# A change to a kernel

A Trainium2 kernel in Tile for eight cores. Each change is traced through the code before it is run; then its result is given, and at the end why.

## The inputs

From the reference program:

~~~python
kernel_name = 'mk_seq_preln_d1_jaxref_r4_1765f0'
~~~

The reference program's inputs, by name, type and shape, before any split over the cores:

~~~text
L0_attn_sequence_output: bfloat16 [2, 4096, 256]
L0_attn_Wq: bfloat16 [256, 256]
L0_attn_bq: bfloat16 [256]
L0_attn_Wk: bfloat16 [256, 256]
L0_attn_bk: bfloat16 [256]
L0_attn_Wv: bfloat16 [256, 256]
L0_attn_bv: bfloat16 [256]
L0_ffn_bn_gamma: bfloat16 [256]
L0_ffn_bn_beta: bfloat16 [256]
L0_ffn_w_q: bfloat16 [2048, 256]
L0_ffn_keys_p: bfloat16 [8, 64, 2, 128]
L0_ffn_down: bfloat16 [16384, 256]
L0_ffn_up: bfloat16 [16384, 256]
~~~

## The kernel

This version passes the check below.

~~~python
import numpy as np
import concourse.bass as bass
from concourse import mybir
DT = mybir.dt
A = mybir.AluOpType
F = mybir.ActivationFunctionType
AX = mybir.AxisListType
MAGIC = 12582912.0
P23 = 8388608.0
NP = 128
NE = 16
L1_ACT = (5, 7)
BIAS_A = {'l1s': -194.5, 'l1x': 15.5, 'l1t': 539.0, 'l1e': -86.5, 'l1a': 159.0, 'l1p': 494.5, 'K1': 340.5, 'Q1': 122.0, 'K2': 97.5, 'Q2': -300.5, 'eK1': 359.0, 'eQ1': 205.5, 'eK2': -374.5, 'eQ2': 74.0, 'vp0': 93.0, 'vp2': 480.5, 'vp4': -143.5, 'vp6': 280.5, 've': -364.0, 'xb': 273.5, 'yc': 157.0, 'x2e': -156.5, 'x2c': 242.5, 'wcp': -443.5, 'wce': -30.0, 'he': -421.5, 'hg': 290.0, 'sc': 289.0, 'tt': 405.5, 'ex': 110.0, 'tp': -47.5, 'te': -354.5, 'pv': 381.0, 'ya': -33.0, 'yb': 182.5, 'yg': 48.0, 'x2f': 196.5, 'x2p': -84.5, 'bns': 541.0}
T_A = (293.5, 566.0, -51.0, 382.5, 479.5, 256.5, -110.0, -336.5)
for _n in range(8):
    BIAS_A.update({k + str(_n): T_A[_n] for k in (
        "sc", "tt", "ex", "tp", "te", "pv", "ya", "yb", "yg", "x2f", "x2p", "bns")})
RP = (3, 2, 3, 3)
DIRECT = ((), (), (3, 7), (3, 6))
PM = ((1, 4), (), (2,), (1,))
W = {'O0': -861.0, 'S0': 1301.0, 'U00': -1024.5, 'U01': 381.5, 'O1': -648.5, 'S1': 1722.5, 'U10': 1429.5, 'U11': 1009.0, 'O2': -1419.0, 'S2': 1056.5, 'U20': -171.0, 'U21': -442.5, 'O3': 640.0, 'S3': -457.5, 'U30': 1577.0, 'U31': 1425.5, 'T0': 1322.5, 'T1': 467.0, 'T2': -647.5, 'T3': 147.5, 'T4': 542.5, 'T5': 349.5, 'T6': -942.0, 'T7': -1168.0, 'sa3': -423.0, 'D2': -260.5, 'D1': -581.5, 'sp3': 348.5, 'sp1': 1081.5, 'D0': -255.0, 'sa0': -395.0, 'H': -281.5, 'sd2': 449.0, 'sa1': -518.5, 'sd1': -487.5, 'sd3': 416.5, 'sd0': 1075.0, 'D3': -663.5, 'sa2': 448.0, 'sp2': 147.0, 'sp0': 429.0}
BIAS = {"hp": W.get("H", 0.0)}
for _m in range(4):
    _s = str(_m)
    BIAS.update({k + _s: W.get("O" + _s, 0.0) for k in ("rr", "rm", "pr", "shc", "shp")})
    BIAS.update({k + _s: W.get("D" + _s, 0.0) for k in ("dp", "da", "dd")})
    BIAS.update({k + _s: W.get("S" + _s, 0.0) + W.get(k + _s, 0.0) for k in ("sp", "sa", "sd")})
    BIAS.update({"up%d_%d" % (_m, _q): W.get("U%d%d" % (_m, _q), 0.0) for _q in range(2)})
for _n in range(8):
    BIAS.update({k + str(_n): W.get("T%d" % _n, 0.0) for k in (
        "sim", "pack", "m", "lix", "zz", "tanh", "ec", "th", "t8", "mm", "y8")})
GROUP = [list(range(8))]
def input_shard_spec():
    return {}
def _masks():
    q = np.arange(128)[:, None]
    k = np.arange(132)[None, :]
    base = np.where((k - q >= 0) & (k - q <= 4), 0.0, -1e30).astype(np.float32)
    out = np.zeros((8, 128, 3, 132), np.float32)
    for c in range(8):
        out[c, :, 0] = base
        out[c, :, 1] = base
        out[c, :, 2] = base
        if c % 4 == 0:
            out[c, :, 1, 0:2] = -1e30
        if c % 4 == 3:
            out[c, :, 2, 130:132] = -1e30
    return out.reshape(8 * 128, 3 * 132)
def _eyes():
    out = np.zeros((128, 2, 2, 128), np.float32)
    for h in range(2):
        for q in range(2):
            for t in range(64):
                out[64 * q + t, h, q, 64 * h + t] = 1.0
    return out.reshape(128, 512)
class Unit:
    __slots__ = ("nm", "eng", "dur", "fn", "deps", "acq", "rel", "bias", "rdy")
    def __init__(self, nm, eng, dur, fn, deps, acq, rel, bias, rdy):
        self.nm, self.eng, self.dur, self.fn, self.deps = nm, eng, dur, fn, deps
        self.acq, self.rel, self.bias, self.rdy = acq, rel, bias, rdy
class Plan:
    LAT = 0.12
    def __init__(self):
        self.units = {}
        self.slots = {}
        self.free_at = {}
        self.weights = {}
        self.gate = ("",)
    def add(self, nm, eng, dur, fn, deps=(), acq=None, rel=None, bias=0.0, rdy=0.0):
        kind = nm.rstrip("0123456789_")
        third = nm.rsplit("_", 1)[0]
        if third not in (kind, nm.split("_")[0]):
            bias += self.weights.get(third, 0.0)
        bias += self.weights.get(kind, 0.0) + self.weights.get(nm.split("_")[0], 0.0)
        self.flex = getattr(self, "flex", {})
        if isinstance(eng, dict):
            self.flex[nm] = eng
            dur = min(eng.values())
            eng = min(eng, key=eng.get)
        self.units[nm] = Unit(nm, eng, dur, fn, [d for d in deps], acq, rel, bias, rdy)
    def run(self, nm):
        u = self.units[nm]
        if nm in self.flex:
            u.fn(u.eng)
        else:
            u.fn()
    def left(self, nm):
        t0 = self.start[nm] + self.units[nm].dur
        out = {}
        for k, u in self.units.items():
            out[u.eng] = max(out.get(u.eng, 0.0), self.start[k] + u.dur - t0)
        return out
    def solve(self):
        U = self.units
        for u in U.values():
            u.deps = [d for d in u.deps if d in U]
        succ = {k: [] for k in U}
        for u in U.values():
            for d_ in u.deps:
                succ[d_].append(u.nm)
        seen = {}
        def tail(k):
            stack = [k]
            while stack:
                x = stack[-1]
                todo = [y for y in succ[x] if y not in seen]
                if todo:
                    stack.extend(todo)
                    continue
                stack.pop()
                seen[x] = U[x].dur + max([seen[y] + self.LAT for y in succ[x]], default=0.0)
            return seen[k]
        prio = {k: tail(k) + U[k].bias for k in U}
        nd = {k: len(U[k].deps) for k in U}
        ready_t = {k: U[k].rdy for k in U}
        engs = ["PE", "ACT", "DVE", "POOL", "NET", "LAT"]
        free = {e: self.free_at.get(e, 0.0) for e in engs}
        cand = {e: [] for e in engs}
        ring = {t: [] for t in self.slots}
        done_u = set()
        owner = {}
        for k in U:
            for r in set(U[k].rel if isinstance(U[k].rel, tuple) else ((U[k].rel,) if U[k].rel else ())):
                level, found = [k], []
                while level and not found:
                    level = [x for y in level for x in U[y].deps]
                    found = [x for x in level if U[x].acq == r]
                for x in found:
                    owner.setdefault(x, set()).add(k)
        def room(k):
            t = U[k].acq
            if t is None or len(ring[t]) < self.slots[t]:
                return True
            return owner.get(ring[t][-self.slots[t]], set()) <= done_u and ring[t][-self.slots[t]] in owner
        for k in U:
            if nd[k] == 0:
                for e in self.flex.get(k, (U[k].eng,)):
                    cand[e].append(k)
        events = []
        order = []
        now = 0.0
        self.start = {}
        while len(order) < len(U):
            progress = False
            for e in engs:
                if free[e] > now + 1e-9:
                    continue
                ok = [k for k in cand[e] if ready_t[k] <= now + 1e-9 and room(k)]
                if e == "DVE" and all(z in self.start for z in self.gate):
                    ok = [k for k in ok if k not in self.flex or now + self.flex[k]["DVE"] < self.start.get("net", now) + 1.2]
                if not ok:
                    continue
                k = max(ok, key=lambda z: prio[z])
                if k in self.flex:
                    for e2 in self.flex[k]:
                        cand[e2].remove(k)
                    U[k].eng, U[k].dur = e, self.flex[k][e]
                else:
                    cand[e].remove(k)
                if U[k].acq:
                    ring[U[k].acq].append(k)
                self.start[k] = now
                order.append(k)
                end = now + U[k].dur
                free[e] = end
                events.append((end, k))
                progress = True
            if progress:
                continue
            nxt = [t for t in free.values() if t > now + 1e-9] + [t for t, _ in events if t > now + 1e-9]
            nxt += [ready_t[k] for e in engs for k in cand[e] if ready_t[k] > now + 1e-9]
            assert nxt, "stuck: " + str([(k, U[k].acq) for e in engs for k in cand[e]][:8])
            now = min(nxt)
            done = [x for x in events if x[0] <= now + 1e-9]
            events = [x for x in events if x[0] > now + 1e-9]
            for t, k in done:
                done_u.add(k)
                for y in succ[k]:
                    nd[y] -= 1
                    lat = (0.2 if U[k].eng == "PE" else self.LAT) if y in self.flex or U[y].eng != U[k].eng else 0.03
                    ready_t[y] = max(ready_t[y], t + lat)
                    if nd[y] == 0:
                        for e2 in self.flex.get(y, (U[y].eng,)):
                            cand[e2].append(y)
        self.makespan = max(self.start[k] + U[k].dur for k in U)
        return order
def build_a(pl, f):
    add = pl.add
    nc = f["nc"]
    pl.slots = {"ab": 6, "x1": 4, "s": 3, "pt": 3, "x2": 3}
    pl.weights = BIAS_A
    pl.gate = ["bns%d" % n for n in range(8)]
    EN = {"ACT": nc.scalar, "DVE": nc.vector, "POOL": nc.gpsimd}
    def at(name, *a):
        return lambda: f[name](*a)
    def on(name, *a):
        return lambda e: f[name](*a, EN[e])
    for j in range(2):
        add("wt%d" % j, "PE", 0.3, at("wtp", j), ["id0"], acq="ab", rdy=(0.2, 0.6)[j], bias=50)
        add("we%d" % j, "ACT", 0.48, at("wte", j), ["wt%d" % j], rel="ab", bias=50)
    add("aq", "PE", 0.54, at("wqkp"), ["we0", "we1"], acq="ab", bias=40)
    add("ae", "ACT", 0.48, at("wqke"), ["aq"], rel="ab", bias=40)
    add("up", "PE", 0.2, at("ubp"), ["we0"], acq="ab", rdy=4.2)
    add("ue", "ACT", 0.2, at("ube"), ["up"], rel="ab")
    add("wv", "POOL", 0.55, (lambda: f["wconv"](2, nc.gpsimd)), rdy=1.0)
    add("ey", "POOL", 0.55, at("eyconv"), ["bnpow"])
    add("bq", "POOL", 0.13, at("bconv"), rdy=4.0, bias=20)
    add("id0", "POOL", 0.2, at("idconv"), rdy=-0.3, bias=60)
    add("id", "POOL", 0.2, at("idconv2"), ["id0"], bias=50)
    RDK = 10.4
    RD = (0.1, 0.1, 0.9, 0.9, 2.3, 2.3, 3.1, 3.1, 1.7)
    for n in range(9):
        k = n // 2 if n < 8 else 3
        add("l1s%d" % n, "DVE", 0.34, at("ln1s", n), rdy=RD[n], bias=30)
        if n in L1_ACT:
            add("l1x%d" % n, "ACT", 0.52, at("ln1x", n), ["l1q%d" % k], acq="x1", bias=10)
        else:
            add("l1x%d" % n, "DVE", 0.33, at("ln1x", n), ["l1p%d" % k], acq="x1" if n < 8 else None, bias=10)
        if n < 8:
            add("xb%d" % n, "POOL", 0.66, at("xbv", n), rdy=6.0, bias=-15 - n)
    for k, (lo, hi) in enumerate(((0, 2), (2, 4), (4, 6), (6, 9))):
        add("l1a%d" % k, "DVE", 0.075 * (hi - lo), at("ln1a", lo, hi), ["l1s%d" % n for n in range(lo, hi)], bias=20)
        add("l1p%d" % k, "POOL", 0.45 + 0.18 * (hi - lo), at("ln1p", lo, hi), ["l1a%d" % k], bias=20)
        if any(n in L1_ACT for n in range(lo, hi)):
            add("l1q%d" % k, "DVE", 0.08, at("ln1q", lo, hi), ["l1p%d" % k], bias=40)
    for n in (0, 2, 4, 6):
        add("l1t%d" % n, "PE", 0.3, at("ln1t", n), ["id", "l1x%d" % n, "l1x%d" % (n + 1)], acq="ab", rel=("x1", "x1"), bias=20)
        add("l1e%d" % n, {"ACT": 0.48, "DVE": 0.6}, 0, on("ln1e", n), ["l1t%d" % n], rel="ab", bias=20)
    add("l1t8", "PE", 0.1, at("ln1t", 8), ["l1x8", "id"], acq="ab", bias=20)
    add("l1e8", "DVE", 0.16, at("ln1e", 8, nc.vector), ["l1t8"], rel="ab", bias=20)
    for nm, dp in (("Q1", ("l1e0", "l1e2")), ("Q2", ("l1e4", "l1e6"))):
        for co in range(2):
            z = "%s_%d" % (nm, co)
            add(z, "PE", 0.54, at("proj", nm, co), dp + ("ae",), acq="ab", bias=10)
            add("e" + z, {"ACT": 0.58, "DVE": 0.66}, 0, on("proje", nm, co), [z, "ue"], rel="ab", bias=10)
    for n, dp in ((0, ("l1e0", "l1e8")), (2, ("l1e0", "l1e2")), (4, ("l1e2", "l1e4")), (6, ("l1e4", "l1e6")), (8, ("l1e6", "l1e8"))):
        add("vp%d" % n, "PE", 0.54 if n < 8 else 0.27, at("vproj", n), list(dp) + ["wv"], acq="ab")
        add("ve%d" % n, {"ACT": 0.48, "DVE": 0.6} if n < 8 else {"ACT": 0.26, "DVE": 0.33}, 0, on("vproje", n), ["vp%d" % n], rel="ab")
    for n in range(8):
        s = str(n)
        qk = ["eQ%d_0" % (n // 4 + 1), "eQ%d_1" % (n // 4 + 1)]
        qk += ["l1e%d" % (k // 2 * 2) for k in (n - 1, n, n + 1) if 0 <= k < 8] + (["l1e8"] if n in (0, 7) else [])
        add("sc" + s, "PE", 0.26, at("score", n), qk, acq="ab")
        add("tt" + s, "DVE", 0.24, at("ttr", n), ["sc" + s], acq="s", rel="ab", rdy=4.5)
        add("ex" + s, "ACT", 0.4, at("expf", n), ["tt" + s, "tp%d" % (n - 3)], rel="s")
        add("rc" + s, "DVE", 0.08, at("recip", n), ["ex" + s])
        add("tp" + s, "PE", 0.16, at("ptp", n), ["ex" + s], acq="ab")
        add("te" + s, {"ACT": 0.26, "DVE": 0.33}, 0, on("pte", n), ["tp" + s], acq="pt", rel="ab")
        add("pv" + s, "PE", 0.28, at("pv", n), ["te" + s, "ve%d" % (n // 2 * 2), "ve%d" % ((n + 1) // 2 * 2)], acq="ab", rel="pt")
        add("ya" + s, "DVE", 0.41, at("yadd", n), ["pv" + s, "rc" + s, "xb" + s], rel="ab")
        add("yb" + s, "DVE", 0.34, at("ybn", n), ["ya" + s])
        add("yg" + s, "DVE", 0.08, at("yag", n), ["yb" + s])
        add("yp" + s, "POOL", 0.63, at("ypow", n), ["yg" + s])
        add("yc" + s, "POOL", 0.36, at("ycp", n), ["ya" + s], bias=-20)
        add("x2f" + s, "DVE", 0.33, at("x2f", n), ["yp" + s], acq="x2")
        add("x2p" + s, "PE", 0.27, at("x2p", n), ["x2f" + s], acq="ab", rel="x2")
        add("bns" + s, "DVE", 0.42, at("bns", n), ["x2p" + s] + (["bag"] if n == 7 else []))
        add("x2e" + s, "ACT", 0.26, at("x2e", n), ["x2p" + s, "bns" + s], rel="ab", bias=-5)
        add("x2c" + s, "POOL", 0.48, at("x2c", n), ["x2e" + s], bias=-5)
    add("net", "NET", 1.9, at("exchange"), ["bnm2"] + ["bns%d" % n for n in range(8)])
    add("bnagg", "DVE", 0.5, at("bnagg"), ["net"])
    add("bnpow", "POOL", 0.66, at("bnpow"), ["bnagg"])
    add("bnmul", "DVE", 0.35, at("bnmul"), ["bnpow", "bq"])
    for z, e, dur, lo, hi in (("bx0", "DVE", 0.52, 0, 1), ("bx1", "DVE", 0.8, 1, 4), ("bx2", "POOL", 1.5, 4, 8)):
        add(z, e, dur, (lambda e=e, lo=lo, hi=hi: f["bnx"](EN[e], lo * 128, hi * 128)),
            ["bnmul"] + ["x2c%d" % n for n in range(lo, hi)])
    add("sim0", "PE", 1.05, at("sim0"), ["bx0", "wce00", "wce01", "wce10", "wce11"])
    add("bnm2", "POOL", 0.25, at("bnmid"), ["bag"])
    add("bag", "DVE", 0.24, at("bnpre"), ["bns%d" % n for n in range(7)])
    for c in range(2):
        for q in range(2):
            z = "%d%d" % (c, q)
            add("wcp" + z, "PE", 0.5, at("wcp", c, q), [], acq="ab", rdy=RDK, bias=-40)
            add("wce" + z, {"ACT": 0.48, "DVE": 0.6}, 0, on("wce", c, q), ["wcp" + z], rel="ab", bias=-40)
    last = None
    for c in range(NE):
        add("he%d" % c, "PE", 0.54, at("hep", c), rdy=19.4, deps=["x2c0", "x2c1", "x2c2", "x2c3"], acq="ab", bias=-60 - c)
        add("hg%d" % c, "ACT", 0.48 + (1.28 if c == 0 else 0), at("hee", c),
            ["he%d" % c, "ex7"] + ([last] if last else []), rel="ab", bias=-60 - c)
        last = "hg%d" % c
    names = set(pl.units)
    for u in pl.units.values():
        u.deps = [x for x in u.deps if x in names]
def build(pl, f):
    add = pl.add
    nc = f["nc"]
    pl.slots = {"simp": 1, "big": 2, "uu": 2, "ss": 3}
    pl.weights = BIAS
    def at(name, *a):
        return lambda: f[name](*a)
    hs = ["ha%d" % u for u in range(NE // 2, 32)]
    for u in range(NE // 2, 32):
        add("hp%d" % u, "PE", 1.05, at("h_pe", u), acq="big")
        add("ha%d" % u, "ACT", 0.92, at("h_act", u), ["hp%d" % u], rel="big")
    for n in range(8):
        s = str(n)
        if n:
            add("sim" + s, "PE", 1.05, at("sim", n), ["pack%d" % (n - 1)], acq="simp")
        add("pack" + s, "DVE", 1.14, at("pack", n), ["sim" + s] + ["m%d_%d" % (n - 2, k) for k in range(4)], rel="simp" if n else None)
        for k in range(4):
            add("m%d_%d" % (n, k), "DVE", 0.54, at("max1", n, k), ["pack" + s, "ec%d" % (n - 2), "lix%d" % (n - 2)])
        mx = ["m%d_%d" % (n, k) for k in range(4)]
        add("lix" + s, "DVE", 0.14, at("lixf", n), mx)
        add("zz" + s, "POOL", 0.83, (lambda n=n: f["stair"](f["zz"][n % 3], f["lst"][n % 2])), mx + ["y8%d" % (n - 3)])
        add("tanh" + s, "ACT", 0.23, (lambda n=n: nc.scalar.activation(
            f["th"][n % 3][:], f["zz"][n % 3][:], F.Tanh, scale=0.5)), ["zz" + s])
        add("ec" + s, "POOL", 1.35, at("ecdf", n), ["lix" + s, "zz" + s])
        add("th" + s, "POOL", 0.9, at("thf", n), ["ec" + s, "tanh" + s])
        add("t8" + s, "DVE", 1.05, at("t8f", n), ["zz" + s])
        add("mm" + s, "POOL", 0.5, (lambda n=n: nc.gpsimd.tensor_tensor(
            f["ms"][n % 3][:], f["ms"][n % 3][:], f["ee"][n % 3][:], A.mult)), ["t8" + s, "th" + s])
        add("y8" + s, "DVE", 0.72, at("y8f", n), ["mm" + s, "dp%d" % (n // 2 - 2)])
    for m in range(4):
        s = str(m)
        add("dp" + s, "PE", 0.45, at("dec_pe", m), ["y8%d" % (2 * m), "y8%d" % (2 * m + 1)], acq="uu")
        add("da" + s, "ACT", 0.17, at("dec_act", m), ["dp" + s], rel="uu")
        add("dd" + s, "POOL", 3.31, at("dec_pool", m), ["da" + s])
        prs = ["pr%d_%d_%d" % (m - 1, q, k) for q in range(2) for k in range(4)]
        add("shc" + s, "ACT", 1.92, at("shc", m), ["dd" + s] + ["rr%d_%d" % (m - 1, q) for q in range(4)])
        add("shp%s_0" % s, "ACT", 0.5, at("shp", m, 0), ["dd" + s] + prs)
        for k, dur, pv in ((2, 0.4, 0), (4, 0.6, 2), (8, 1.05, 4)):
            add("shp%s_%d" % (s, k), "ACT", dur, at("shp", m, k), ["shp%s_%d" % (s, pv)])
        for q in range(4):
            wr = ["sp%d_%d" % (m - 2, g) for g in range(8)] + (hs if m == 1 else [])
            add("rr%s_%d" % (s, q), "DVE", 0.335, at("rrow", m, q), ["shc" + s, "rr%s_0" % s if q else ""] + wr)
            if q < RP[m]:
                add("rm%s_%d" % (s, q), "POOL", 2.25, (lambda m=m, q=q: f["rmul"](m, q, nc.gpsimd)), ["rr%s_%d" % (s, q)])
            else:
                add("rm%s_%d" % (s, q), "DVE", 0.6, (lambda m=m, q=q: f["rmul"](m, q, nc.vector)), ["rr%s_%d" % (s, q)])
        for q in range(2):
            for k in range(4):
                add("pr%s_%d_%d" % (s, q, k), "DVE", 0.67, at("prow", m, q, k),
                    ["shp%s_8" % s] + ["sp%d_%d" % (m - 1, q * 4 + g) for g in range(4)])
        for g in range(8):
            z = "%s_%d" % (s, g)
            add("sp" + z, "PE", 0.5, at("s_pe", m, g), ["rm%s_%d" % (s, q) for q in range(4)]
                + ["pr%s_%d_%d" % (s, g // 4, k) for k in range(4)], acq="big")
            lastg = m == 3 and g >= 4
            if lastg:
                direct = g in DIRECT[m]
                if not direct:
                    add("sa" + z, "ACT", 0.92, at("s_act", m, g), ["sp" + z], acq="ss", rel="big")
                for hf in range(2):
                    add("sd%s_%d" % (z, hf), "DVE", 0.62 if direct else 0.34, at("s_half", m, g, hf, direct),
                        [("sp" if direct else "sa") + z] + (["sd%s_0" % z] if hf else []) + hs,
                        rel=("big" if direct else "ss") if hf else None)
            elif g in DIRECT[m]:
                add("sd" + z, "DVE", 1.2, at("s_dir", m, g), ["sp" + z] + hs[:max(0, 16 - NE // 2)] + (hs if m > 1 else []), rel="big")
            else:
                add("sa" + z, "ACT", 0.92, at("s_act", m, g), ["sp" + z], acq="ss", rel="big")
                onp = g in PM[m]
                add("sd" + z, "POOL" if onp else "DVE", 2.3 if onp else 0.6,
                    (lambda m=m, g=g, e=onp: f["s_mul"](m, g, nc.gpsimd if e else nc.vector)),
                    ["sa" + z] + hs[:max(0, 16 - NE // 2)] + (hs if m > 1 else []), rel="ss")
        for q in range(2):
            for k in range(4):
                add("up%s_%d_%d" % (s, q, k), "PE", 1.31 if k == 0 else 1.05, at("up_pe", m, q, k),
                    ["sd%s_%d" % (s, q * 4 + g) + ("_%d" % (k // 2) if m == 3 and q else "") for g in range(4)]
                    + ["up%s_%d_%d" % (s, q, k - 1)],
                    acq="uu" if k == 0 else None)
            add("ua%s_%d" % (s, q), "ACT", 0.26, at("up_act", m, q), ["up%s_%d_3" % (s, q)], rel="uu")
            add("fl%s_%d" % (s, q), "POOL", 0.4, at("flush", m, q), ["ua%s_%d" % (s, q)], bias=8.0)
            add("bc%s_%d" % (s, q), "NET", 1.46, (lambda: None), ["fl%s_%d" % (s, q)])
            add("wt%s_%d" % (s, q), "LAT", 1.5, (lambda: None), ["bc%s_%d" % (s, q)])
            add("st%s_%d" % (s, q), "NET", 1.6, (lambda: None), ["wt%s_%d" % (s, q)])
def kernel(tc, ins, outs):
    nc = tc.nc
    bf, f32, f32r, i32 = DT.bfloat16, DT.float32, DT.float32r, DT.int32
    xin = ins["L0_attn_sequence_output"].rearrange("b s d -> (b s) d")
    out = outs[0].rearrange("b s d -> (b s) d")
    pid = nc.partition_id()
    base = pid * 1024
    c_id = nc.inline_tensor(np.eye(128, dtype=np.float32), name="c_id")
    c_eyes = nc.inline_tensor(_eyes(), name="c_eyes")
    c_mask = nc.inline_tensor(_masks(), name="c_mask")
    def pool(name, bufs=1, side=None):
        return tc.sbuf_pool(name=name, bufs=bufs, side=side, reuse_waits="tile")
    pers_g = pool("pers", side="left")
    pers = pers_g.__enter__()
    psa_g = tc.psum_pool(name="psa", bufs=8, reuse_waits="tile")
    psa = psa_g.__enter__()
    def big():
        return ps.tile([NP, 1024], f32, name="big", tag="big", bufs=2)
    def simp():
        return ps.tile([NP, 1024], f32, name="simp", tag="simp", bufs=1)
    def uu():
        return ps.tile([NP, 512], f32, name="uu", tag="uu", bufs=2)
    idf = pers.tile([NP, NP], f32, name="idf")
    iota = pers.tile([NP, 64], i32, name="iota")
    negh = pers.tile([NP, 16], f32, name="negh")
    ysb = [pers.tile([NP, 256], f32r, name=f"y{n}") for n in range(8)]
    downT = pers.tile([NP, 2, 4096], bf, name="downT", tag="du", bufs=1)
    eyes = pers.tile([NP, 4, NP], f32r, name="eyes")
    x2tb = pers.tile([NP, 2, 1024], bf, name="x2tb")
    wb_g = pool("wb", side="right")
    wb = wb_g.__enter__()
    wc = wb.tile([NP, 2, 1024], f32r, name="wc")
    xn = wb.tile([NP, 2, 1024], f32r, name="xn")
    x2t = xn[:].bitcast(f32)
    bnw = wb.tile([NP, 16], f32, name="bnw")
    vpk = [wb.tile([NP, 16, 64], f32, name=f"vpk{i}") for i in range(2)]
    lst = [wb.tile([NP, 16, 8], f32, name=f"lst{i}") for i in range(2)]
    lix = [wb.tile([NP, 16, 8], f32, name=f"lix{i}") for i in range(2)]
    ecd = [wb.tile([NP, 16, 8], f32, name=f"ecd{i}") for i in range(2)]
    zz = [wb.tile([NP, 8, 20], f32, name=f"zz{i}") for i in range(3)]
    ee = [wb.tile([NP, 8, 20], f32, name=f"ee{i}") for i in range(3)]
    th = [wb.tile([NP, 8, 20], f32, name=f"th{i}") for i in range(3)]
    ms = [wb.tile([NP, 8, 20], f32, name=f"ms{i}") for i in range(3)]
    t8 = [wb.tile([NP, 8, 8], f32, name=f"t8{i}") for i in range(2)]
    y8 = [wb.tile([NP, 2, 8, 8], f32, name=f"y8{m}") for m in range(2)]
    a2_g = pool("a2", side="right")
    a2 = a2_g.__enter__()
    bnst = a2.tile([NP, 2, 7, 6], f32, name="bnst")
    bnpm = a2.tile([NP, 2, 2], f32, name="bnpm")
    bnsd = a2.tile([NP, 2, 9], f32, name="bnsd")
    bnall = a2.tile([NP, 8, 18], f32, name="bnall")
    nc.gpsimd.memset(bnsd[:, :, 0:1], 896.0)
    g0_g = pool("g0", side="left")
    g0 = g0_g.__enter__()
    Gh = [g0.tile([NP, 32, 512], bf, name="g0"), None]
    a1_g = pool("a1", side="left")
    a1 = a1_g.__enter__()
    xr = a2.tile([NP, 8, 256], bf, name="xr")
    xhalo = a2.tile([4, 256], bf, name="xhalo")
    wqkv_b = a1.tile([NP, 3, 2, 256], bf, name="wqkv_b")
    mask = a2.tile([NP, 3, 132], f32, name="mask")
    bqk_b = a2.tile([NP, 4, 2], bf, name="bqk_b")
    bvb = a2.tile([NP, 256], bf, name="bvb")
    wq = a1.tile([NP, 16, 256], bf, name="wq")
    kt8 = a1.tile([NP, 8, NP], bf, name="kt8")
    prev = (pid + 7) % 8
    nxt = (pid + 1) % 8
    nc.scalar.dma_start(out=idf[:], in_=c_id[:, :])
    for j, nm in enumerate(("Wk", "Wq", "Wv")):
        nc.scalar.dma_start(out=wqkv_b[:, j], in_=ins["L0_attn_" + nm].rearrange("(c p) d -> p c d", p=NP))
    for q in range(4):
        nc.sync.dma_start(
            out=xr[:, 2 * q:2 * q + 2, :],
            in_=xin[bass.ds(base + q * 256, 256), :].rearrange("(n p) d -> p n d", p=NP))
        if q == 1:
            nc.sync.dma_start(out=xhalo[0:2, :], in_=xin[bass.ds(prev * 1024 + 1022, 2), :])
            nc.sync.dma_start(out=xhalo[2:4, :], in_=xin[bass.ds(nxt * 1024, 2), :])
    for j, nm in ((1, "L0_attn_bq"), (2, "L0_ffn_bn_gamma"), (3, "L0_ffn_bn_beta")):
        nc.sync.dma_start(out=bqk_b[:, j, :], in_=ins[nm].rearrange("(c p) -> p c", p=NP))
    nc.sync.dma_start(out=mask[:], in_=c_mask[bass.ds(pid * 128, 128), :].rearrange("p (a b) -> p a b", a=3))
    nc.sync.dma_start(out=bvb[:], in_=ins["L0_attn_bv"][:].unsqueeze(0).broadcast_to([NP, 256]))
    nc.sync.dma_start(out=wq[:], in_=ins["L0_ffn_w_q"].rearrange("(g p) d -> p g d", p=NP))
    eyf = a2.tile([NP, 4, NP], f32, name="eyf")
    nc.sync.dma_start(out=eyf[:], in_=c_eyes.rearrange("p (a b) -> p a b", a=4))
    nc.sync.dma_start_transpose(out=kt8[:].rearrange("d h r -> d (h r)").unsqueeze(1),
                                in_=ins["L0_ffn_keys_p"].rearrange("h k p d -> (h k p) d"))
    for q in range(4):
        nc.sync.dma_start_transpose(out=downT[:, :, q * 1024:(q + 1) * 1024],
                                    in_=ins["L0_ffn_down"][q * 1024:(q + 1) * 1024, :])
    zt = a1.tile([NP, 512], bf, name="zt")
    nc.vector.memset(zt[:], 0.0)
    wp = psa.tile([NP, 512], f32, name="wp", tag="ab", bufs=6)
    for _ in range(10):
        nc.tensor.matmul(wp[:], zt[:, 0:128], zt[:], start=True, stop=True)
    nc.gpsimd.memset(negh[:], -0.5)
    negs = pers.tile([NP, 9], f32, name="negs")
    for k in (1, 2, 4, 8):
        nc.gpsimd.memset(negs[:, k:k + 1], -float(k))
    nc.gpsimd.iota(iota[:], [[1, 64]], base=0, channel_multiplier=0)
    x1t = a1.tile([NP, 2, 1032], f32r, name="x1t")
    idr = a2.tile([NP, NP], f32r, name="idr")
    idb = a2.tile([NP, NP], bf, name="idb")
    wT = a1.tile([NP, 2, 2, 256], bf, name="wT")
    wqk = a1.tile([NP, 2, 256], f32r, name="wqk")
    ub = a1.tile([NP, 2], f32, name="ub")
    prb = [a2.tile([NP, 256], f32r, name=f"pr{i}") for i in range(3)]
    for i in range(3):
        nc.vector.memset(prb[i][:, 132:256].bitcast(f32), 0.0)
    wqkv = a1.tile([NP, 3, 2, 256], f32r, name="wqkv")
    bqk = wb.tile([NP, 4, 2], f32, name="bqk")
    st = a2.tile([NP, 9, 6], f32, name="st")
    mv = a2.tile([NP, 9, 2], f32, name="mv")
    ve = a2.tile([NP, 9], f32, name="ve")
    rs = a2.tile([NP, 9], f32, name="rs")
    nc.gpsimd.memset(mv[:], 1.0)
    nmr = a2.tile([NP, 9], f32, name="nmr")
    def a512():
        return psa.tile([NP, 512], f32, name="ab", tag="ab", bufs=6)
    qt = a1.tile([NP, 2, 1024], f32r, name="qt")
    v = a1.tile([NP, 9, 256], f32r, name="v")
    nc.gpsimd.memset(v[:, 8, :].bitcast(f32), 0.0)
    sm = a2.tile([NP, 8, 4], f32, name="sm")
    st2 = a2.tile([NP, 8, 6], f32, name="st2")
    mv2 = a2.tile([NP, 8, 2], f32, name="mv2")
    ve2 = a2.tile([NP, 8], f32, name="ve2")
    rs2 = a2.tile([NP, 8], f32, name="rs2")
    t_ = {}
    def wconv(j, eng):
        (eng.copy if eng is nc.scalar else eng.tensor_copy)(wqkv[:, j], wqkv_b[:, j])
    def bconv():
        nc.gpsimd.tensor_copy(bqk[:, 1:4], bqk_b[:, 1:4])
    def eyconv():
        nc.gpsimd.tensor_copy(eyes[:], eyf[:])
    def idconv():
        nc.gpsimd.tensor_copy(idb[:], idf[:])
    def idconv2():
        nc.gpsimd.tensor_copy(idr[:], idf[:])
    def ln1s(n):
        rows, src = (NP, xr[:, n, :]) if n < 8 else (4, xhalo[:, :])
        nc.vector.bn_stats(st[0:rows, n, :], src)
    def ln1a(lo, hi):
        for n in range(lo, hi):
            rows = NP if n < 8 else 4
            nc.vector.bn_aggr(mv[0:rows, n, :], st[0:rows, n, :])
    def ln1p(lo, hi):
        nc.gpsimd.tensor_scalar(ve[:, lo:hi], mv[:, lo:hi, 1], 1e-5, None, A.add)
        nc.gpsimd.tensor_tensor(rs[:, lo:hi], ve[:, lo:hi], negh[:, 0:hi - lo], A.pow)
    def ln1q(lo, hi):
        nc.vector.scalar_tensor_tensor(nmr[:, lo:hi], mv[:, lo:hi, 0], -1.0, rs[:, lo:hi], A.mult, A.mult)
    def ln1x(n):
        if n < 8:
            x1 = t_["x1", n] = a2.tile([NP, 256], f32r, name="x1", tag="x1", bufs=4)
            if n in L1_ACT:
                nc.scalar.activation(x1[:], xr[:, n, :], F.Identity, bias=nmr[:, n:n + 1], scale=rs[:, n:n + 1])
            else:
                nc.vector.tensor_scalar(x1[:], xr[:, n, :], mv[:, n, 0:1], rs[:, n:n + 1], A.subtract, A.mult)
        else:
            x1 = t_["x1", n] = a2.tile([4, 256], f32r, name="x1h")
            nc.vector.tensor_scalar(x1[:], xhalo[:, :], mv[0:4, 8, 0:1], rs[0:4, 8:9], A.subtract, A.mult)
    def ln1t(n):
        tp = t_["x1p", n] = ar512()
        if n == 8:
            for c in range(2):
                nc.tensor.transpose(tp[:, c * 4:c * 4 + 4], t_["x1", 8][:, c * 128:(c + 1) * 128], idr[0:4, 0:4])
            return
        for k in range(2):
            x1 = t_.pop(("x1", n + k))
            for c in range(2):
                nc.tensor.transpose(tp[:, c * 256 + k * 128:c * 256 + (k + 1) * 128], x1[:, c * 128:(c + 1) * 128], idr[:])
    def copy(eng, dst, src):
        (eng.copy if eng is nc.scalar else eng.tensor_copy)(dst, src)
    def ln1e(n, eng):
        tp = t_.pop(("x1p", n))
        if n == 8:
            hv = tp[:, 0:8].rearrange("p (c t) -> p c t", c=2)
            nc.vector.tensor_copy(x1t[:, :, 0:2], hv[:, :, 0:2])
            nc.vector.tensor_copy(x1t[:, :, 1026:1028], hv[:, :, 2:4])
            return
        copy(eng, x1t[:, :, 2 + n * 128:2 + (n + 2) * 128], tp[:].rearrange("p (c t) -> p c t", c=2))
    def abf():
        return psa.tile([NP, 512], bf, name="abf", tag="ab", bufs=6)
    def wtp(j):
        p = t_["wt", j] = abf()
        for e in range(2):
            for c in range(2):
                nc.tensor.transpose(p[:, e * 256 + c * 128:e * 256 + (c + 1) * 128],
                                    wqkv_b[:, j, c, e * 128:(e + 1) * 128], idb[:])
    def wte(j):
        nc.scalar.copy(wT[:, j], t_.pop(("wt", j))[:].rearrange("p (e d) -> p e d", e=2))
    def wqkp():
        p = t_["wqk"] = a512()
        for c in range(2):
            for e in range(2):
                nc.tensor.matmul(p[:, c * 256:(c + 1) * 256], wT[:, 1, e, c * 128:(c + 1) * 128], wT[:, 0, e, :],
                                 start=e == 0, stop=e == 1)
    def wqke():
        nc.scalar.copy(wqk[:], t_.pop("wqk")[:].rearrange("p (c d) -> p c d", c=2))
    def ubp():
        p = t_["ub"] = a512()
        for c in range(2):
            for e in range(2):
                nc.tensor.matmul(p[:, c:c + 1], wT[:, 0, e, c * 128:(c + 1) * 128], bqk_b[:, 1, e:e + 1],
                                 start=e == 0, stop=e == 1)
    def ube():
        nc.scalar.copy(ub[:], t_.pop("ub")[:, 0:2])
    PROJ = {"Q1": (2, 514), "Q2": (514, 1026)}
    def proj(nm, co):
        lo, hi = PROJ[nm]
        p = t_[nm, co] = a512()
        for ci in range(2):
            nc.tensor.matmul(p[:], wqk[:, ci, co * 128:(co + 1) * 128], x1t[:, ci, lo:hi], start=ci == 0, stop=ci == 1)
    def proje(nm, co, eng):
        lo, hi = PROJ[nm]
        p = t_.pop((nm, co))
        if eng is nc.scalar:
            nc.scalar.activation(qt[:, co, lo - 2:hi - 2], p[:], F.Identity, bias=ub[:, co:co + 1])
        else:
            nc.vector.tensor_scalar(qt[:, co, lo - 2:hi - 2], p[:], ub[:, co:co + 1], None, A.add)
    def ar512():
        return psa.tile([NP, 512], f32r, name="abr", tag="ab", bufs=6)
    def vproj(n):
        p = t_["v", n] = a512()
        rows, cnt = (NP, 2) if n < 8 else (4, 1)
        for k in range(cnt):
            for ci in range(2):
                nc.tensor.matmul(p[0:rows, k * 256:(k + 1) * 256], x1t[:, ci, (n + k) * 128:(n + k) * 128 + rows],
                                 wqkv[:, 2, ci, :], start=ci == 0, stop=ci == 1)
    def vproje(n, eng):
        p = t_.pop(("v", n))
        if n == 8:
            copy(eng, v[0:4, 8, :], p[0:4, 0:256])
        else:
            copy(eng, v[:, n:n + 2, :], p[:].rearrange("p (n d) -> p n d", d=256))
    def score(n):
        sp = t_["sc", n] = a512()
        for ci in range(2):
            nc.tensor.matmul(sp[:, 0:132], qt[:, ci, n * 128:(n + 1) * 128], x1t[:, ci, n * 128:n * 128 + 132],
                             start=ci == 0, stop=ci == 1)
    def ttr(n):
        s = t_["s", n] = a2.tile([NP, 132], f32, name="s", tag="s", bufs=3)
        mi = 1 if n == 0 else (2 if n == 7 else 0)
        nc.vector.tensor_tensor_reduce(s[:], t_.pop(("sc", n))[:, 0:132], mask[:, mi, :], -0.0625, 3e38, A.add, A.min,
                                       accum_out=sm[:, n, 0:1])
    def expf(n):
        nc.scalar.activation(prb[n % 3][:, 0:132], t_.pop(("s", n))[:], F.Exp, bias=sm[:, n, 0:1], scale=-1.0,
                             accum_out=sm[:, n, 1:2])
    def recip(n):
        nc.vector.reciprocal(sm[:, n, 2:3], sm[:, n, 1:2])
    def ptp(n):
        tp = t_["tp", n] = ar512()
        for k in range(2):
            nc.tensor.transpose(tp[:, k * 128:(k + 1) * 128], prb[n % 3][:, k * 128:(k + 1) * 128], idr[:])
    def pte(n, eng):
        pt = t_["pt", n] = a2.tile([NP, 256], f32r, name="pt", tag="pt", bufs=3)
        copy(eng, pt[:], t_.pop(("tp", n))[:, 0:256])
    def pv(n):
        ao = t_["ao", n] = a512()
        pt = t_.pop(("pt", n))
        for k in range(2):
            nc.tensor.matmul(ao[:, 0:256], pt[:, k * 128:(k + 1) * 128], v[:, n + k, :], start=k == 0, stop=k == 1)
    def yadd(n):
        y32 = t_["y", n]
        nc.vector.scalar_tensor_tensor(y32[:], t_.pop(("ao", n))[:, 0:256], sm[:, n, 2:3], y32[:], A.mult, A.add)
    def xbv(n):
        y32 = t_["y", n] = a2.tile([NP, 256], f32, name="y32", tag="y32", bufs=8)
        nc.gpsimd.tensor_tensor(y32[:], xr[:, n, :], bvb[:], A.add)
    def ybn(n):
        nc.vector.bn_stats(st2[:, n, :], t_["y", n][:])
    def yag(n):
        nc.vector.bn_aggr(mv2[:, n, :], st2[:, n, :])
    def ypow(n):
        nc.gpsimd.tensor_scalar(ve2[:, n:n + 1], mv2[:, n, 1:2], 1e-5, None, A.add)
        nc.gpsimd.tensor_tensor(rs2[:, n:n + 1], ve2[:, n:n + 1], negh[:, 0:1], A.pow)
    def ycp(n):
        nc.gpsimd.tensor_copy(ysb[n][:], t_["y", n][:])
    def x2f(n):
        x2 = t_["x2", n] = a2.tile([NP, 256], f32, name="x2", tag="x2", bufs=3)
        nc.vector.tensor_scalar(x2[:], t_["y", n][:], mv2[:, n, 0:1], rs2[:, n:n + 1], A.subtract, A.mult)
    def x2p(n):
        tp2 = t_["x2t", n] = a512()
        x2 = t_.pop(("x2", n))
        for c in range(2):
            nc.tensor.transpose(tp2[:, c * 128:(c + 1) * 128], x2[:, c * 128:(c + 1) * 128], idf[:])
    def x2e(n):
        nc.scalar.copy(x2t[:, :, n * 128:(n + 1) * 128], t_["x2t", n][:, 0:256].rearrange("p (c t) -> p c t", c=2))
    def bns(n):
        for c in range(2):
            nc.vector.bn_stats(bnst[:, c, n, :] if n < 7 else bnsd[:, c, 3:9], t_["x2t", n][:, c * 128:(c + 1) * 128])
    def bnpre():
        for c in range(2):
            nc.vector.bn_aggr(bnpm[:, c, :], bnst[:, c, :, :])
    def bnmid():
        nc.gpsimd.tensor_copy(bnsd[:, :, 1:2], bnpm[:, :, 0:1])
        nc.gpsimd.tensor_scalar(bnsd[:, :, 2:3], bnpm[:, :, 1:2], 896.0, None, A.mult)
    def x2c(n):
        x2d = x2tb[:, :, (n // 2) * 256:(n // 2 + 1) * 256].rearrange("p c (q h t) -> p c h q t", q=2, h=2)
        for c in range(2):
            nc.gpsimd.tensor_copy(x2d[:, c, n % 2], x2t[:, c, n * 128:(n + 1) * 128].rearrange("p (q t) -> p q t", q=2))
    def wcp(c, q):
        p = t_["wc", c, q] = a512()
        for h in range(8):
            nc.tensor.matmul(p[:, h * 64:(h + 1) * 64], wq[:, q * 8 + h, c * 128:(c + 1) * 128],
                             kt8[:, h, :].rearrange("d (k p) -> d p k", p=2)[:, q, :], start=True, stop=True)
    def wce(c, q, eng):
        copy(eng, wc[:, c, q * 512:(q + 1) * 512], t_.pop(("wc", c, q))[:])
    def hep(c):
        p = t_["he", c] = a512()
        for ci in range(2):
            nc.tensor.matmul(p[:], downT[:, ci, c * 128:(c + 1) * 128], x2tb[:, ci, 0:512], start=ci == 0, stop=ci == 1)
    def hee(c):
        nc.scalar.activation(Gh[0][:, c, :], t_.pop(("he", c))[:], F.Gelu)
    def exchange():
        with tc.collective(replica_groups=GROUP, shared_outs=[bnall[:]], sems=1) as cc:
            (recv,) = cc.sems
            inc = cc.remote_dma_broadcast_einops(bnall[:], bnsd[:].rearrange("p a b -> p (a b)"),
                                                 remote_sem=recv, repeat="R p f -> S p R f")
            cc.wait_inc(recv, inc, acquire=[bnall[:]])
    bv4 = bnw[:, 0:4].rearrange("p (c k) -> p k c", k=2)
    def bnagg():
        for c in range(2):
            nc.vector.bn_aggr(bnw[:, 2 * c:2 * c + 2], bnall[:, :, c * 9:(c + 1) * 9])
        nc.vector.tensor_scalar(bnw[:, 4:6], bv4[:, 1, :], 1e-5, None, A.add)
    def bnpow():
        nc.gpsimd.tensor_tensor(bnw[:, 6:8], bnw[:, 4:6], negh[:, 0:2], A.pow)
    def bnmul():
        nc.vector.tensor_tensor(bnw[:, 8:10], bnw[:, 6:8], bqk[:, 2, :], A.mult)
        nc.vector.tensor_tensor(bnw[:, 10:12], bv4[:, 0, :], bnw[:, 8:10], A.mult)
        nc.vector.tensor_tensor(bnw[:, 12:14], bqk[:, 3, :], bnw[:, 10:12], A.subtract)
    def bnx(eng, lo, hi):
        for c in range(2):
            eng.tensor_scalar(xn[:, c, lo:hi], x2t[:, c, lo:hi], bnw[:, 8 + c:9 + c], bnw[:, 12 + c:13 + c], A.mult, A.add)
    simq = {}
    def simmm(p, n):
        for q in range(2):
            for ci in range(2):
                nc.tensor.matmul(p[:, q * 512:(q + 1) * 512], xn[:, ci, n * 128:(n + 1) * 128],
                                 wc[:, ci, q * 512:(q + 1) * 512], start=ci == 0, stop=ci == 1)
    def sim0():
        simq[0] = psa.tile([NP, 1024], f32, name="simp0", tag="simp0", bufs=1)
        simmm(simq[0], 0)
    pa = Plan()
    build_a(pa, locals())
    man = tc.manual_schedule(engines={mybir.EngineType.PE, mybir.EngineType.Activation,
                                      mybir.EngineType.DVE, mybir.EngineType.Pool})
    man.__enter__()
    for nm in pa.solve():
        pa.run(nm)
    man.__exit__(None, None, None)
    a2_g.__exit__(None, None, None)
    a1_g.__exit__(None, None, None)
    gp_g = pool("gp", side="left")
    gp = gp_g.__enter__()
    Gh[1] = gp.tile([NP, 32, 512], bf, name="g1")
    upsb = gp.tile([NP, 32, 256], bf, name="upsb")
    nc.sync.dma_start(out=upsb[:], in_=ins["L0_ffn_up"][0:4096, :].rearrange("(c p) d -> p c d", p=NP))
    hbig = {}
    def h_pe(u):
        q, c = u // 16, u % 16 * 2
        p = hbig[u] = big()
        for k in range(2):
            for ci in range(2):
                nc.tensor.matmul(p[:, k * 512:(k + 1) * 512], downT[:, ci, (c + k) * 128:(c + k + 1) * 128],
                                 x2tb[:, ci, q * 512:(q + 1) * 512], start=ci == 0, stop=ci == 1)
    def h_act(u):
        q, c = u // 16, u % 16 * 2
        nc.scalar.activation(Gh[q][:, c:c + 2, :], hbig.pop(u)[:].rearrange("p (k t) -> p k t", k=2), F.Gelu)
    pl = Plan()
    unit = pl.add
    def sim(n):
        simq[n] = simp()
        simmm(simq[n], n)
    def pack(n):
        nc.vector.scalar_tensor_tensor(
            vpk[n % 2][:].bitcast(i32), simq.pop(n)[:].bitcast(i32).rearrange("p (g k) -> p g k", k=64), -64,
            iota[:].unsqueeze(1).broadcast_to([NP, 16, 64]), A.bitwise_and, A.bitwise_or)
    def max1(n, k):
        for g in range(4 * k, 4 * k + 4):
            nc.vector.max(lst[n % 2][:, g, :], vpk[n % 2][:, g, :])
    def lixf(n):
        nc.vector.tensor_scalar(lix[n % 2][:].bitcast(i32), lst[n % 2][:].bitcast(i32), 63, 0x4B000000,
                                A.bitwise_and, A.bitwise_or)
    def stair(dst, src):
        s0, s1 = src[:, 0:8, :], src[:, 8:16, :]
        nc.gpsimd.tensor_tensor(dst[:, :, 0:8], s0[:, :, 0:1].broadcast_to([NP, 8, 8]), s1, A.add)
        nc.gpsimd.tensor_tensor(dst[:, :, 8:12], s0[:, :, 1:2].broadcast_to([NP, 8, 4]), s1[:, :, 0:4], A.add)
        nc.gpsimd.tensor_tensor(dst[:, :, 12:16].rearrange("p h (a b) -> p h a b", a=2),
                                s0[:, :, 2:4].unsqueeze(3).broadcast_to([NP, 8, 2, 2]),
                                s1[:, :, 0:2].unsqueeze(2).broadcast_to([NP, 8, 2, 2]), A.add)
        nc.gpsimd.tensor_tensor(dst[:, :, 16:20], s0[:, :, 4:8], s1[:, :, 0:1].broadcast_to([NP, 8, 4]), A.add)
    def ecdf(n):
        i, j = n % 2, n % 3
        nc.gpsimd.tensor_scalar(ecd[i][:, 0:8, :], lix[i][:, 0:8, :], -P23, 64.0, A.add, A.mult)
        nc.gpsimd.tensor_scalar(ecd[i][:, 8:16, :], lix[i][:, 8:16, :], -P23 + 1.0, 1.0, A.add, A.mult)
        stair(ee[j], ecd[i])
    def thf(n):
        j = n % 3
        nc.gpsimd.tensor_scalar(th[j][:], th[j][:], 0.25, 0.0, A.mult, A.add)
        nc.gpsimd.tensor_tensor(ee[j][:], ee[j][:], th[j][:], A.add)
    def t8f(n):
        for h in range(8):
            nc.vector.max(t8[n % 2][:, h, :], zz[n % 3][:, h, :])
        nc.vector.tensor_tensor(ms[n % 3][:], zz[n % 3][:], t8[n % 2][:, :, 7:8].broadcast_to([NP, 8, 20]), A.is_ge)
    def y8f(n):
        for h in range(8):
            nc.vector.max(y8[(n // 2) % 2][:, n % 2, h, :], ms[n % 3][:, h, :])
    d_g = pool("dp", side="right")
    d = d_g.__enter__()
    pp = [d.tile([NP, 64, NP], bf, name=f"pp{q}") for q in range(2)]
    st_ = {}
    def dt_(nm, shape, ty, bufs=1):
        return d.tile(shape, ty, name=nm, tag=nm, bufs=bufs)
    def dec_pe(m):
        p = st_["dp", m] = uu()
        nc.tensor.transpose(p[:, 0:128], y8[m % 2][:].rearrange("p a h k -> p (a h k)"), idf[:])
    def dec_act(m):
        y = st_["y", m] = dt_("ybt", [NP, NP], f32, 2)
        nc.scalar.copy(y[:], st_.pop(("dp", m))[:, 0:128])
    def dec_pool(m):
        y = st_.pop(("y", m))
        r, t1_, t2_, dd = (dt_(k, [NP, NP], f32) for k in ("r", "t1", "t2", "dd"))
        wv, pf, cb = st_[m] = tuple(dt_(k, [NP, NP], bf, 4) for k in ("wv", "pf", "cb"))
        g = nc.gpsimd
        g.tensor_scalar(r[:], y[:], MAGIC, MAGIC, A.add, A.subtract)
        g.tensor_scalar(t1_[:], r[:], -64.5, 1.0 / 128, A.add, A.mult)
        g.tensor_scalar(cb[:], t1_[:], MAGIC, MAGIC, A.add, A.subtract)
        g.tensor_scalar(t2_[:], cb[:], -128.0, 0.0, A.mult, A.add)
        g.tensor_tensor(pf[:], t2_[:], r[:], A.add)
        g.tensor_tensor(dd[:], y[:], r[:], A.subtract)
        g.tensor_scalar(wv[:], dd[:], 2.0, 0.5, A.mult, A.add)
    def shc(m):
        wv, pf, cb = st_[m]
        cbs = st_["cbs", m] = dt_("cbs", [NP, 8, NP], bf)
        nc.scalar.copy(cbs[:, 0, :], cb[:])
        for k in (1, 2, 4):
            nc.scalar.activation(cbs[:, k:2 * k, :], cbs[:, 0:k, :], F.Identity, bias=negs[:, k:k + 1])
    def shp(m, k):
        wv, pf, cb = st_[m]
        if k == 0:
            pbs = st_["pbs", m] = dt_("pbs", [NP, NP, 16], bf)
            nc.scalar.copy(pbs[:, :, 0], pf[:])
            k = 1
        pbs = st_["pbs", m]
        nc.scalar.activation(pbs[:, :, k:2 * k], pbs[:, :, 0:k], F.Identity, bias=negs[:, k:k + 1])
    def rrow(m, q):
        if q == 0:
            if m % 2:
                st_["rr", m] = pers.tile([NP, 2, 32, NP], bf, name="rr1", tag="du", bufs=1)[:, 0]
            else:
                st_["rr", m] = dt_("rr", [NP, 32, NP], bf)[:]
        rv = st_["rr", m][:, q * 8:(q + 1) * 8, :]
        nc.vector.tensor_scalar(rv, st_["cbs", m][:], float(q * 8), None, A.is_equal)
    def rmul(m, q, eng):
        rv = st_["rr", m][:, q * 8:(q + 1) * 8, :]
        eng.tensor_tensor(rv, rv, st_[m][0][:].unsqueeze(1).broadcast_to([NP, 8, NP]), A.mult)
    def prow(m, q, k):
        for p0 in (32 * k, 32 * k + 16):
            nc.vector.tensor_scalar(pp[q][:, :, p0:p0 + 16], st_["pbs", m][:, q * 64:(q + 1) * 64, :], float(p0 + 1), None,
                                    A.is_equal)
    def gvw(m, g):
        o = m % 2 * 256 + g // 4 * 128
        return Gh[m // 2][:, :, o:o + 128].rearrange("p c (h t) -> p c h t", h=2)[:, :, :, g % 4 * 16:(g % 4 + 1) * 16]
    def s_pe(m, g):
        rr = st_["rr", m]
        sp = st_["sp", m, g] = big()
        for k in range(16):
            tau = g * 16 + k
            for t in range(2):
                nc.tensor.matmul(sp[:, t * 512 + k * 32:t * 512 + k * 32 + 32],
                                 pp[tau // 64][t * 64:(t + 1) * 64, tau % 64, :],
                                 rr[t * 64:(t + 1) * 64, :, tau], start=True, stop=True)
    def s_act(m, g):
        ss = st_["ss", m, g] = dt_("ss", [NP, 32, 2, 16], bf, 3)
        nc.scalar.copy(ss[:].rearrange("p c h t -> p h t c"),
                       st_.pop(("sp", m, g))[:].rearrange("p (h t c) -> p h t c", h=2, t=16))
    def s_mul(m, g, eng):
        gv = gvw(m, g)
        eng.tensor_tensor(gv, gv, st_.pop(("ss", m, g))[:], A.mult)
    def s_dir(m, g):
        gv = gvw(m, g)
        nc.vector.tensor_tensor(gv, gv, st_.pop(("sp", m, g))[:].rearrange("p (h t c) -> p c h t", h=2, t=16), A.mult)
    def s_half(m, g, hf, direct):
        gv = gvw(m, g)[:, hf * 16:(hf + 1) * 16]
        key = ("sp" if direct else "ss", m, g)
        src = st_[key][:].rearrange("p (h t c) -> p c h t", h=2, t=16) if direct else st_[key][:]
        nc.vector.tensor_tensor(gv, gv, src[:, hf * 16:(hf + 1) * 16], A.mult)
    def up_pe(m, q, k):
        if k == 0:
            u = st_["u", m, q] = uu()
            for h in range(2):
                nc.tensor.matmul(u[:, 0:256], eyes[:, h * 2 + q, :], ysb[2 * m + h][:], start=h == 0, stop=False)
        u = st_["u", m, q]
        o = m % 2 * 256 + q * 128
        for c in range(8 * k, 8 * k + 8):
            nc.tensor.matmul(u[:, 0:256], Gh[m // 2][:, c, o:o + 128], upsb[:, c, :], start=False, stop=c == 31)
    def up_act(m, q):
        ob = st_["ob", m, q] = pers.tile([NP, 256], bf, name="ob", tag="ob", bufs=4)
        nc.scalar.copy(ob[:], st_.pop(("u", m, q))[:, 0:256])
    def flush(m, q):
        land = nc.dram_tensor(f"land{m}{q}", [8, NP, 256], bf)
        with tc.collective(replica_groups=GROUP, shared_outs=[land[:, :, :]], sems=1) as cc:
            (recv,) = cc.sems
            inc = cc.remote_dma_broadcast_einops(land[:, :, :], st_["ob", m, q][:],
                                                 remote_sem=recv, repeat="R p f -> S R p f")
            cc.wait_inc(recv, inc, acquire=[land[:, :, :]])
        tail.append((m, q, land))
    def store(m, q, land):
        ov = out.rearrange("(r m h q t) d -> m h q r t d", r=8, m=4, h=2, q=2)
        for h in range(2):
            nc.sync.dma_start(out=ov[m, h, q], in_=land[:, h * 64:(h + 1) * 64, :])
    tail = []
    psa_g.__exit__(None, None, None)
    psg = tc.psum_pool(name="ps", bufs=3, reuse_waits="tile")
    ps = psg.__enter__()
    pl.free_at = pa.left("sim0")
    build(pl, locals())
    order = pl.solve()
    man = tc.manual_schedule(engines={mybir.EngineType.PE, mybir.EngineType.Activation,
                                      mybir.EngineType.DVE, mybir.EngineType.Pool})
    man.__enter__()
    for nm in order:
        pl.run(nm)
    man.__exit__(None, None, None)
    for arm in tc.Switch({mybir.EngineType.SP: pid}, 8):
        if arm == 0:
            for a in tail:
                store(*a)
    d_g.__exit__(None, None, None)
    gp_g.__exit__(None, None, None)
    g0_g.__exit__(None, None, None)
    psg.__exit__(None, None, None)
    wb_g.__exit__(None, None, None)
    pers_g.__exit__(None, None, None)
~~~

## The check

Each version is built for the chip and then run in the instruction-level simulator with its race detector on. The run must end, and the outputs must be finite and agree with the reference within bounds. A version can fail by a data race, a semaphore race, a deadlock, NaN or inf, wrong values, a read of memory that it has not written, or a refusal by the build. The simulator fills memory that was never written with NaN and refuses most reads of bytes that still belong to an earlier tile. Tile gives a tile its slot at its first write; tiles of one tag take their slots in the order in which the code first writes them, while other ready work may be reordered; a deadlock over slots is found when the kernel is built.

## Change 1, to the kernel above

~~~diff
--- before.py
+++ after.py
@@ -198,6 +198,8 @@
     for j in range(2):
         add("wt%d" % j, "PE", 0.3, at("wtp", j), ["id0"], acq="ab", rdy=(0.2, 0.6)[j], bias=50)
         add("we%d" % j, "ACT", 0.48, at("wte", j), ["wt%d" % j], rel="ab", bias=50)
+    for k in range(2):
+        add("w%d" % k, "PE", 0.45, at("warm", 1), ["aq"], rdy=2.6 + 0.5 * k, bias=-500)
     add("aq", "PE", 0.54, at("wqkp"), ["we0", "we1"], acq="ab", bias=40)
     add("ae", "ACT", 0.48, at("wqke"), ["aq"], rel="ab", bias=40)
     add("up", "PE", 0.2, at("ubp"), ["we0"], acq="ab", rdy=4.2)
@@ -257,7 +259,7 @@
         add("bns" + s, "DVE", 0.42, at("bns", n), ["x2p" + s] + (["bag"] if n == 7 else []))
         add("x2e" + s, "ACT", 0.26, at("x2e", n), ["x2p" + s, "bns" + s], rel="ab", bias=-5)
         add("x2c" + s, "POOL", 0.48, at("x2c", n), ["x2e" + s], bias=-5)
-    add("net", "NET", 1.9, at("exchange"), ["bnm2"] + ["bns%d" % n for n in range(8)])
+    add("net", "NET", 1.6, at("exchange"), ["bnm2"] + ["bns%d" % n for n in range(8)])
     add("bnagg", "DVE", 0.5, at("bnagg"), ["net"])
     add("bnpow", "POOL", 0.66, at("bnpow"), ["bnagg"])
     add("bnmul", "DVE", 0.35, at("bnmul"), ["bnpow", "bq"])
@@ -278,6 +280,8 @@
         add("hg%d" % c, "ACT", 0.48 + (1.28 if c == 0 else 0), at("hee", c),
             ["he%d" % c, "ex7"] + ([last] if last else []), rel="ab", bias=-60 - c)
         last = "hg%d" % c
+    for k in range(6):
+        add("v%d" % k, "PE", 0.44, at("warm", 2), ["he%d" % (NE - 1)], bias=-900)
     names = set(pl.units)
     for u in pl.units.values():
         u.deps = [x for x in u.deps if x in names]
@@ -455,7 +459,7 @@
     zt = a1.tile([NP, 512], bf, name="zt")
     nc.vector.memset(zt[:], 0.0)
     wp = psa.tile([NP, 512], f32, name="wp", tag="ab", bufs=6)
-    for _ in range(10):
+    for _ in range(12):
         nc.tensor.matmul(wp[:], zt[:, 0:128], zt[:], start=True, stop=True)
     nc.gpsimd.memset(negh[:], -0.5)
     negs = pers.tile([NP, 9], f32, name="negs")
@@ -700,6 +704,10 @@
             for ci in range(2):
                 nc.tensor.matmul(p[:, q * 512:(q + 1) * 512], xn[:, ci, n * 128:(n + 1) * 128],
                                  wc[:, ci, q * 512:(q + 1) * 512], start=ci == 0, stop=ci == 1)
+    def warm(k):
+        for _ in range(k):
+            nc.tensor.matmul(warmp[:, 0:512], zt[:, 0:128], zt[:], start=True, stop=True)
+    warmp = psa.tile([NP, 1024], f32, name="warmp", tag="simp0", bufs=1)
     def sim0():
         simq[0] = psa.tile([NP, 1024], f32, name="simp0", tag="simp0", bufs=1)
         simmm(simq[0], 0)
@@ -717,7 +725,7 @@
     gp = gp_g.__enter__()
     Gh[1] = gp.tile([NP, 32, 512], bf, name="g1")
     upsb = gp.tile([NP, 32, 256], bf, name="upsb")
-    nc.sync.dma_start(out=upsb[:], in_=ins["L0_ffn_up"][0:4096, :].rearrange("(c p) d -> p c d", p=NP))
+    nc.scalar.dma_start(out=upsb[:], in_=ins["L0_ffn_up"][0:4096, :].rearrange("(c p) d -> p c d", p=NP))
     hbig = {}
     def h_pe(u):
         q, c = u // 16, u % 16 * 2
~~~

### Trace

**Step 1. The hunks in order.**
- `build_a` gains units `w0`, `w1` on PE. Each calls `warm(1)`, depends on `aq`, has bias -500 and acquires nothing.
- `net` has its modelled duration cut from 1.9 to 1.6.
- Units `v0`..`v5` are added on PE. Each calls `warm(2)`, depends on `he15`, and has bias -900.
- The opening loop on `wp` goes from 10 to 12 matmuls.
- `warm` and `warmp` are added: a [128,1024] f32 PSUM tile, tag `simp0`, bufs=1, the tag that `sim0` uses.
- The `upsb` load moves from `nc.sync` to `nc.scalar`.

**Step 2. Names and operands.** `build_a(pa, locals())` comes after `def warm`, so `f["warm"]` resolves. `warmp` is bound before the plan runs. Unit names `w0` and `v0` collide with no existing unit (`wt0`, `we0`, `wv`, `vp0`, `ve0`). The weight lookups for kinds `w` and `v` find nothing in `BIAS_A`.

The operands are `zt[:, 0:128]` and `zt[:]`, bf16 in SBUF, zeroed by `nc.vector.memset(zt[:], 0.0)`. The output is 512 fp32 columns, one 2 KiB bank, which the Trainium skill's PSUM page gives as the limit of one matmul. All are legal, and every read byte is written first.

**Step 3. PSUM space.** Tag `ab` holds 6 slots of one bank. Tag `simp0` holds one slot of 4096 bytes, two banks. 6 + 2 = 8 banks. `warmp` has the shape of `simp0` and adds no bank.

**Step 4. Can warm-up data reach a result?** `warmp` is never read. `simmm` writes q=0 and q=1, one bank each, with `start=ci == 0`. Each bank's first matmul therefore clears the bits and overwrites, as the PSUM page describes for `first_mm`. Zeros or bits left by `warm` do not enter the sum. `wp` with 12 matmuls overwrites itself, still before any `ab` tile.

**Step 5. One slot, two tiles.** `warmp` takes the slot at its first write, by `w0`. The `simp0` tile is first written in `sim0`, and needs `warmp` released, which depends on every accessor: two from `w`, twelve from `v`. Inside `manual_schedule`, PE keeps the emitted order. Question: can a `v` unit be emitted after `sim0`?

No dependency forbids it: `sim0` lists `["bx0", "wce00", ...]`, no `v`. If one lands later, `sim0` waits for a release that needs a matmul behind it on PE: a deadlock. The order then rests on the times in `solve`.

**Step 6. The `w` units.** They need `aq` and times 2.6 and 3.1. At priority near -500 they yield to any ready unit other than the `v` units. PE has idle time while LN1 arrives (`RD` reaches 3.1), long before `sim0`. They sit safely early.

**Step 7. When does `he15` run?** Let T be the end of `ex7`. `hg0` needs `ex7` and costs 1.76; each later `hg` costs 0.48 plus 0.03. The `hg` bias is 290 - 60 - c, above `x2e` at about -161, so the chain wins ACT when its `he` is ready.

`he15` acquires `ab`, and six slots mean it follows about `hg9`: T + 1.8 + 9 × 0.51, near T + 6.4. The four or so late `x2e` units, which also release `ab`, can add up to about 1.2. `he15` therefore ends between about T + 7.0 and T + 8.2. Six `v` units of 0.44 take 2.64, so the last `v` starts between about T + 9.2 and T + 10.4.

**Step 8. When is `sim0` ready?** After `ex7` the tile-7 chain runs `tp`, `te`, `pv`, `ya`, `yb`, `yg`, `yp`, `x2f`, `x2p`, `bns`. With the plan's latencies this is about 4.45 uncontended. Then come `net` 1.72, `bnagg` 0.62, `bnpow` 0.78, `bnmul` 0.47, `bx0` 0.55 and 0.12 to PE: 4.26. The floor is near T + 8.7.

The chain is not uncontended. `T_A[7]` is -336.5, the lowest, while `tt7` carries 405.5 - 336.5 = 69. That exceeds `ya6` at -33 - 110 = -143, so `tt7` and `ex7` can run before tile 6's later DVE work. Tile 6's `ya`, `yb`, `yg`, `x2f`, `bns` (about 1.6) and perhaps some of tile 2's then precede `ya7`. `bag` is a further DVE item before `bns7`. This moves `sim0` towards T + 9.5 to T + 11.

**Step 9. Comparing the two.** At the floor, `sim0` would overtake the last `v` units, since its priority is near +1 against -900. With the DVE backlog counted, all six `v` units fit before it in most of the range. Cutting `net` by 0.3 tightens this. The printed lines do not settle it by hand; the ranges overlap, and the suspicion stays open as a possible build-time deadlock.

**Step 10. `net` and the second plan.** The duration affects only the order in `solve` and the engine it picks for flexible units. Dependencies of `exchange` and `bnagg` are unchanged, and `cc.wait_inc(recv, inc, acquire=[bnall[:]])` still orders the landed data. `pl.free_at = pa.left("sim0")` may shift the second order, but its slots still follow `acq` and `rel`.

**Step 11. `upsb` on ACT.** It is a plain copy with no cast; the DMA page allows SP and ACT alike for such copies. `gp` reuses `a1`'s bytes, so the load waits for the stage-A readers of the bytes it takes. Those readers depend on no later ACT instruction. There is no cycle; later ACT work is only delayed. `up_pe` reads `upsb` through Tile's tracking.

**Step 12. Forecast.** The only serious risk is a `v` write to `warmp` emitted after `sim0`, which would make the build find a deadlock over the `simp0` slot. The riskiest access is `nc.tensor.matmul(warmp[:, 0:512], ...)` in `v5`; it closes only through the plan's times, where the late `bx0` behind tile 7's DVE queue more probably leaves room for about 2.6 µs of filler. The other places close. A pass is expected by a modest margin, with deadlock as the alternative.

Verdict before the run: it passes the check (chance of passing: 60 in 100).

### Result

The version deadlocked.

~~~text
concourse.bass_interp.DeadlockException: Deadlock detected!
Tile simp0_791 (needed by I-792, InstMatmult from kernel.py::705) is waiting for a slot of tag 'simp0' (without tag= or offset=, a tile's tag is its name) of pool 'psa' (bufs=1); all of that tag's slots are held by warmp_247.
If the tiles on a line above must be live at the same time, raise bufs= for their tag or give some of them another tag.
Core 0, ins I-793, InstMatmult from kernel.py::705 deadlocked waiting for instruction I-792, InstMatmult from kernel.py::705 to start in instruction I-793
Core 0, ins I-794, InstMatmult from kernel.py::705 deadlocked waiting for instruction I-793, InstMatmult from kernel.py::705 to start in instruction I-794
Core 0, ins I-797, InstMatmult from kernel.py::709 deadlocked waiting for instruction I-795, InstMatmult from kernel.py::705 to start in instruction I-797
Core 0, ins I-798, InstMatmult from kernel.py::709 deadlocked waiting for instruction I-797, InstMatmult from kernel.py::709 to start in instruction I-798
Core 0, ins I-799, InstMatmult from kernel.py::709 deadlocked waiting for instruction I-798, InstMatmult from kernel.py::709 to start in instruction I-799
Core 0, ins I-802, InstMatmult from kernel.py::709 deadlocked waiting for instruction I-801, InstMatmult from kernels/tile_own_9
~~~

## Why change 1 failed

Another version passed the same check. Against the failing version:

~~~diff
--- before.py
+++ after.py
@@ -280,8 +280,9 @@
         add("hg%d" % c, "ACT", 0.48 + (1.28 if c == 0 else 0), at("hee", c),
             ["he%d" % c, "ex7"] + ([last] if last else []), rel="ab", bias=-60 - c)
         last = "hg%d" % c
-    for k in range(6):
+    for k in range(3):
         add("v%d" % k, "PE", 0.44, at("warm", 2), ["he%d" % (NE - 1)], bias=-900)
+    pl.units["sim0"].deps.extend("v%d" % k for k in range(3))
     names = set(pl.units)
     for u in pl.units.values():
         u.deps = [x for x in u.deps if x in names]
@@ -459,7 +460,7 @@
     zt = a1.tile([NP, 512], bf, name="zt")
     nc.vector.memset(zt[:], 0.0)
     wp = psa.tile([NP, 512], f32, name="wp", tag="ab", bufs=6)
-    for _ in range(12):
+    for _ in range(10):
         nc.tensor.matmul(wp[:], zt[:, 0:128], zt[:], start=True, stop=True)
     nc.gpsimd.memset(negh[:], -0.5)
     negs = pers.tile([NP, 9], f32, name="negs")
~~~

`warmp` and the tile in `sim0` share tag `simp0` with `bufs=1`. The slot passes on only when every accessor of `warmp` is done, all `v` matmuls included. Nothing in the failing version orders `v0`..`v5` before `sim0`: the deps of `sim0` are `bx0` and the four `wce` units. `solve` places whichever is ready with the higher priority, about +1 for `sim0` against about -900 for a `v`, and the manual schedule keeps that order on PE.

The message shows the outcome. I-792 needs `simp0_791`, whose slot is "held by warmp_247". Behind the `simmm` matmuls at kernel.py::705, PE has I-797, I-798, I-799 and I-802 at kernel.py::709, which by the patched line count is the matmul in `warm`. `sim0` waits for matmuls queued after it. The rule comes from the message and the tile's `bufs=1`.

The repair line `pl.units["sim0"].deps.extend(...)` makes every `v` precede `sim0`, so it cures the cycle. A pending `w` (-500) outranks a `v`, so those two also come first. With that edge in place, going from six units to three, and from 12 to 10 matmuls on `wp`, only shortens the filler.

On a chip. The build stops while the instructions are being ordered, so no program exists and nothing reaches a chip.

The trace in hindsight. Step 5 stated the mechanism correctly, and step 9 left it open ("The printed lines do not settle it by hand"). Step 12 then chose a pass because `bx0` "more probably leaves room". Room in time was assumed where an order was needed: any `v` still waiting when `sim0` becomes ready loses at once, +1 against -900. The absent edge was visible in the dependency lists.

Step 7 is also faulty. It starts the `he` chain from `ex7` and leaves out `rdy=19.4` and the deps `x2c0`..`x2c3`, so the range for the last `v` was not a bound from above. Step 8's shift of `sim0` to between T + 9.5 and T + 11 was a guess about DVE backlog. Which estimate erred more is not run. Step 9's sentence that all six `v` units fit before `sim0` in most of the range did not hold: the message shows `warm` matmuls behind those of `sim0`. Its remark that the lines do not settle the order by hand is true only of rough estimates, since `solve` and its inputs are printed and deterministic, and running it gives the order.

To carry over. When filler work gets a tile under a one-slot tag that a later unit also uses, look for a dependency path from every filler unit to that later unit. In a manual schedule chosen by priorities, estimated durations are no substitute for that path.
